# A change to a kernel

A Trainium2 kernel in Tile. Each change is traced through the code before it is run; then its result is given, and at the end why.

## The inputs

From the reference program:

~~~python
kernel_name = 'mk_perceiver_d1_seqx_r2_420c5b'
~~~

The reference program's inputs, by name, type and shape:

~~~text
x: float32 [8, 64, 512]
ctx_1024: float32 [8, 1601, 512]
L0_xattn_Wq: float32 [512, 512]
L0_xattn_Wk: float32 [512, 512]
L0_xattn_Wv: float32 [512, 512]
L0_xattn_gru_wih: float32 [1536, 512]
L0_xattn_gru_whh: float32 [1536, 512]
L0_xattn_gru_bih: float32 [1536]
L0_xattn_gru_bhh: float32 [1536]
L0_xattn_slot_norm_w: float32 [512]
L0_xattn_input_norm_w: float32 [512]
L0_attn_Wqkv: float32 [1536, 512]
L0_attn_bqkv: float32 [1536]
L0_attn_Wo: float32 [512, 512]
L0_attn_bo: float32 [512]
L0_ffn_router_w: float32 [512, 8]
L0_ffn_router_b: float32 [8]
L0_ffn_routed_w1: float32 [8, 512, 256]
L0_ffn_routed_w3: float32 [8, 512, 256]
L0_ffn_routed_w2: float32 [8, 256, 512]
L0_ffn_shared_w1: float32 [2, 512, 256]
L0_ffn_shared_w3: float32 [2, 512, 256]
L0_ffn_shared_w2: float32 [2, 256, 512]
~~~

## The kernel

This version passes the check below.

~~~python
from contextlib import ExitStack
import concourse.bass as bass
import concourse.tile as tile
from concourse import mybir
from concourse.bass import ts
from concourse.masks import make_identity
from concourse._compat import with_exitstack
F32 = mybir.dt.float32
I32 = mybir.dt.int32
AF = mybir.ActivationFunctionType
ALU = mybir.AluOpType
AX = mybir.AxisListType
P = 128
D = 512
DC = D // P
B, S = 8, 64
NPAIR = B * S // P
M = 1601
MT = 12
TAIL = M - MT * P
NMT = MT + 1
ITERS = 3
HEADS, HD = 16, 32
E, E_SH, HF = 8, 2, 256
TOP = 2
DX = D + 2
NB_MOST = 12
NB = (TOP * B * S + E * (P - 1)) // P
RSQRT_SEED = 0x5F3759DF
GW = 4 * P
GROUPS = tuple((lo, min(lo + GW, M)) for lo in range(0, M, GW))
NG = M // GW
@with_exitstack
def perceiver_kernel(
    ctx: ExitStack,
    tc: tile.TileContext,
    x, ctxp, wq, wk, wv, wihT, whhT, bih, bhh, snw, inw,
    wqkvT, bqkv, woT, bo,
    rw, rb, w1, w3, w2, sw1, sw3, sw2,
    out,
):
    nc = tc.nc
    const = ctx.enter_context(tc.tile_pool(name="const", bufs=1))
    big = ctx.enter_context(tc.tile_pool(name="big", bufs=1))
    small = ctx.enter_context(tc.tile_pool(name="small", bufs=3))
    ps = ctx.enter_context(tc.tile_pool(name="ps", bufs=4, space=bass.MemoryType.PSUM))
    dram = ctx.enter_context(
        tc.tile_pool(name="dram", bufs=1, space=bass.MemoryType.DRAM)
    )
    phase = ctx.enter_context(ExitStack())
    def phase_pool(name):
        phase.close()
        return phase.enter_context(tc.tile_pool(name=name, bufs=1, reuse_waits="tile"))
    SLOTS = {"w": (7, NPAIR * DX), "nat": (5, 4 * D), "ctxT": (5, 4 * D)}
    def chunk(name, tag="w"):
        bufs, width = SLOTS[tag]
        return big.tile([P, width], F32, tag=tag, name=name, bufs=bufs)
    def chunk3(name, tag="w", a=DC):
        return chunk(name, tag)[:, :2048].rearrange("p (a f) -> p a f", a=a)
    def bank(name, tag="ring"):
        return ps.tile([P, 512], F32, tag=tag, name=name)
    copies = [0]
    def evacuate(dst, src):
        copies[0] += 1
        if copies[0] % 2:
            nc.vector.tensor_copy(dst, src)
        else:
            nc.scalar.copy(dst, src)
    def rsqrt(dst, v, n, name):
        nc.vector.tensor_scalar(
            dst.bitcast(I32), v.bitcast(I32), 1, None, ALU.logical_shift_right
        )
        nc.vector.tensor_scalar(
            dst.bitcast(I32), dst.bitcast(I32), -1.0, float(RSQRT_SEED), ALU.mult, ALU.add
        )
        t = small.tile([P, 2 * NMT], F32, tag="newton", name=f"newton_{name}")[:, :n]
        for _ in range(3):
            nc.vector.tensor_mul(t, dst, dst)
            nc.vector.scalar_tensor_tensor(t, t, -0.5, v, ALU.mult, ALU.mult)
            nc.vector.scalar_tensor_tensor(dst, t, 1.5, dst, ALU.add, ALU.mult)
    ident = const.tile([P, P], F32, name="ident")
    make_identity(nc, ident)
    def transpose4(src, name, rows=P, tag="ring"):
        pt = bank(f"tr_{name}", tag).rearrange("p (c m) -> p c m", c=DC)
        for c in range(DC):
            nc.tensor.transpose(pt[:, c, :rows], src[:rows, ts(c, P)], ident[:rows, :rows])
        return pt[:, :, :rows]
    xall = const.tile([P, NPAIR, D], F32, name="xall")
    def queue(dst, src):
        return tc.keep_in_program_order(nc.sync.dma_start(dst, src))
    def load_w(src, j, name, eng=None, dst=None):
        t = chunk3(name) if dst is None else dst
        issue = eng if eng is queue else eng.dma_start
        issue(t, src[:, ts(j, 512)].rearrange("(c p) f -> p c f", p=P))
        return t
    wq_s, wk_s = chunk3("wq", "nat"), chunk3("wk", "nat")
    for c in range(DC):
        nc.scalar.dma_start(wq_s[:, c, :], wq[ts(c, P), :])
        queue(wk_s[:, c, :], wk[ts(c, P), :])
    snw_s = const.tile([P, DC], F32, name="snw_s")
    inw_s = const.tile([P, DC], F32, name="inw_s")
    with nc.allow_non_contiguous_dma(reason="two short vectors onto partitions"):
        nc.gpsimd.dma_start(snw_s, snw.rearrange("(c p) -> p c", p=P))
        nc.gpsimd.dma_start(inw_s, inw.rearrange("(c p) -> p c", p=P))
    queue(xall, x.rearrange("(t p) d -> p t d", p=P))
    qscale = const.tile([P, DC], F32, name="qscale")
    nc.vector.tensor_scalar_mul(qscale, inw_s, float(D) ** -0.5)
    rw_s = const.tile([P, DC, E], F32, name="rw_s")
    nc.gpsimd.dma_start(rw_s, rw.rearrange("(c p) e -> p c e", p=P))
    wih_s = [chunk3("wih_0"), chunk3("wih_1")]
    wvv = load_w(wv, 0, "wv", queue)
    load_w(wihT, 0, "wih_0", queue, wih_s[0])
    rb_b = const.tile([P, E], F32, name="rb_b")
    nc.gpsimd.dma_start(rb_b, rb.partition_broadcast(P))
    ones = const.tile([P, 1], F32, name="ones")
    nc.gpsimd.memset(ones, 1.0)
    def matmul4(dst, lhsT, rhs, start=True, stop=True):
        for c in range(DC):
            nc.tensor.matmul(
                dst, lhsT=lhsT(c), rhs=rhs(c),
                start=start and c == 0, stop=stop and c == DC - 1,
            )
    pw = [bank(f"pwqk_{dc}") for dc in range(DC)]
    for c in range(DC):
        for dc in range(DC):
            nc.tensor.matmul(
                pw[dc], lhsT=wq_s[:, c, ts(dc, P)], rhs=wk_s[:, c, :],
                start=c == 0, stop=c == DC - 1,
            )
    def layernorm(src, name, n=1):
        mv = small.tile([P, NPAIR, 2], F32, tag="mv", name=f"mv_{name}")
        for i in range(n):
            st = small.tile([P, 6], F32, tag="bnst", name=f"bnst_{name}_{i}")
            nc.vector.bn_stats(st, src[:, i, :])
            nc.vector.bn_aggr(mv[:, i, :], st)
        v = small.tile([P, NPAIR], F32, tag="lnv", name=f"lnv_{name}")[:, :n]
        r = small.tile([P, NPAIR], F32, tag="lnr", name=f"lnr_{name}")[:, :n]
        nc.vector.tensor_scalar_add(v, mv[:, :n, 1], 1e-5)
        rsqrt(r, v, n, f"ln_{name}")
        return mv, r
    def normalised(dst, src, mv, r, i):
        nc.vector.tensor_scalar(
            dst, src, mv[:, i, 0:1], r[:, i : i + 1], ALU.subtract, ALU.mult
        )
    mv0, r0 = layernorm(xall, "in", NPAIR)
    kept = [
        [
            dram.tile([P, DC * (hi - lo)], F32, name=f"kept_{b}_{g}")
            for g, (lo, hi) in enumerate(GROUPS)
        ]
        for b in range(B)
    ]
    rms_of, inv_of = {}, {}
    lead = [(t, it) for t in (0, 2) for it in range(ITERS)]
    trail = [(t, it) for t in (1, 3) for it in range(ITERS)]
    stages = [("X", lead[0]), ("X", trail[0]), ("Y", lead[0])]
    for n in range(1, len(lead)):
        stages += [("X", lead[n]), ("Y", trail[n - 1]), ("X", trail[n]), ("Y", lead[n])]
    stages.append(("Y", trail[-1]))
    HW = 2 * D
    tiles = {}
    places = {"nat": [], "ctxT": []}
    held = {"tail": 0, "tailT": 0}
    plan = {tag: [] for tag in (*places, *held)}
    BUFS = {"tail": 2, "tailT": 2}
    def widen(tag, n):
        for i in range(n):
            c = chunk(f"ring_{tag}_{len(tiles)}_{i}", tag)
            places[tag] += [c[:, :HW], c[:, HW : 2 * HW]]
    for pos, (half, (t, it)) in enumerate(stages):
        if half == "Y" or it == 0:
            for k in range(MT // 2):
                for j in range(2):
                    plan["nat"].append((pos, ("row", half, t, it, j, k)))
            for j in range(2):
                plan["tail"].append((pos, ("row", half, t, it, j, MT // 2)))
        if half == "X":
            kind = "col" if it else "made"
            for g in range(NG):
                for ch in range(2):
                    for j in range(2):
                        plan["ctxT"].append((pos, (kind, half, t, it, j, g, ch)))
            for j in range(2):
                plan["tailT"].append((pos, (kind, half, t, it, j, NG)))
    def by_chunk(ct):
        return ct.rearrange("p (c m) -> p c m", m=GW)
    def tail_columns(name):
        return big.tile(
            [P, DC * TAIL], F32, tag="tailT", name=f"pT_{name}", bufs=BUFS["tailT"]
        )
    def load(tag, key):
        kind, half, t, it, j, k = key[:6]
        b, name = 2 * t + j, f"{2 * t + j}_{k}_{half}{it}"
        if tag == "ctxT":
            ct = places[tag].pop(0)
            queue(ct, kept[b][k][:, ts(key[6], HW)])
            tiles[key] = ct
        elif tag == "tailT":
            held[tag] += 1
            ct = tail_columns(name)
            queue(ct, kept[b][k])
            tiles[key] = ct
        elif tag == "nat":
            c = places[tag].pop(0)
            src = ctxp[b, : MT * P, :].rearrange("(p i) d -> p i d", i=MT)
            queue(c.rearrange("p (a f) -> p a f", a=2), src[:, 2 * k : 2 * k + 2, :])
            tiles[key] = c
        else:
            held[tag] += 1
            tl = big.tile([P, D], F32, tag="tail", name=f"tail_{name}", bufs=BUFS["tail"])
            queue(tl[:TAIL], ctxp[b, MT * P :, :])
            tiles[key] = tl
    def pump():
        while True:
            ready = [
                (q[0][0], tag) for tag, q in plan.items()
                if q and q[0][1][0] != "made"
                and (places[tag] if tag in places else held[tag] < BUFS[tag])
            ]
            if not ready:
                return
            tag = min(ready)[1]
            load(tag, plan[tag].pop(0)[1])
    def made(tag, t, j, *which):
        key = ("made", "X", t, 0, j, *which)
        n = next(i for i, (_, k) in enumerate(plan[tag]) if k == key)
        assert all(k[0] == "made" for _, k in plan[tag][:n])
        plan[tag].pop(n)
        if tag in places:
            ct = places[tag].pop(0)
        else:
            held[tag] += 1
            ct = tail_columns(f"{2 * t + j}_a")
        tiles[key] = ct
        return ct
    def done(tag, *tiles):
        if tag in places:
            places[tag] += tiles
        else:
            held[tag] -= len(tiles)
        pump()
    def row_tile(half, t, it, j, i):
        c = tiles[("row", half, t, it, j, i // 2)]
        return c[:, ts(i % 2, D)] if i < MT else c[:TAIL]
    def row_used(half, t, it, j, i):
        c = tiles[("row", half, t, it, j, i // 2)]
        if i == MT:
            done("tail", c)
        elif i % 2:
            done("nat", c)
    def prepare(t):
        ss = small.tile([P, NMT, 2], F32, tag="pss", name=f"pss_{t}", bufs=4)
        nc.gpsimd.memset(ss, 0.0)
        for g, (lo, hi) in enumerate(GROUPS):
            for j in range(2):
                b = 2 * t + j
                if g < NG:
                    ct = [made("ctxT", t, j, g, ch) for ch in range(2)]
                    parts = [by_chunk(c) for c in ct]
                else:
                    ct = [made("tailT", t, j, g)]
                    c3 = ct[0].rearrange("p (c m) -> p c m", c=DC)
                    parts = [c3[:, ts(ch, 2), :] for ch in range(2)]
                for i in range(lo // P, (hi + P - 1) // P):
                    src = row_tile("X", t, 0, j, i)
                    k = src.shape[0]
                    pt = transpose4(src, f"p_{b}_{i}", k, "gate")
                    cols = slice(i * P - lo, i * P - lo + k)
                    nc.vector.tensor_copy(parts[0][:, :, cols], pt[:, :2, :])
                    nc.scalar.copy(parts[1][:, :, cols], pt[:, 2:, :])
                    nc.scalar.activation(
                        src, src, AF.Square, accum_out=ss[:k, i, j : j + 1]
                    )
                    row_used("X", t, 0, j, i)
                for ch, c in enumerate(ct):
                    dst = kept[b][g][:, ts(ch, HW)] if g < NG else kept[b][g]
                    nc.gpsimd.dma_start(dst, c)
            yield g
        v = small.tile([P, NMT, 2], F32, tag="pv", name=f"pv_{t}", bufs=2)
        nc.vector.tensor_scalar(v, ss, 1.0 / D, 1e-6, ALU.mult, ALU.add)
        ri = const.tile([P, NMT, 2], F32, name=f"inv_{t}")
        flat = "p i j -> p (i j)"
        rsqrt(ri.rearrange(flat), v.rearrange(flat), 2 * NMT, f"p_{t}")
        rms = const.tile([P, NMT, 2], F32, name=f"rms_{t}")
        nc.vector.tensor_mul(rms, v, ri)
        inv_of[t], rms_of[t] = ri, rms
    bq_t = const.tile([P, 3 * HEADS], F32, name="bq_t")
    b_i = const.tile([P, 3 * D], F32, name="b_i")
    b_hn = const.tile([P, D], F32, name="b_hn")
    nc.gpsimd.dma_start(b_i, bih.partition_broadcast(P))
    nc.gpsimd.dma_start(b_hn, bhh[2 * D :].partition_broadcast(P))
    work = phase_pool("slot_work")
    widen("nat", SLOTS["nat"][0] - 2)
    widen("ctxT", SLOTS["ctxT"][0])
    pump()
    load_w(wihT, 1, "wih_1", queue, wih_s[1])
    wih_2 = []
    for c, tag in enumerate(("r", "z", "sT", "quT")):
        w = work.tile([P, D], F32, tag=tag, name=f"wih_2_{c}", bufs=1 if c < 2 else 2)
        queue(w, wihT[ts(c, P), 2 * D :])
        wih_2.append(w)
    wqk = chunk3("wqk")
    for dc in range(DC):
        if dc % 2:
            nc.vector.tensor_scalar_mul(wqk[:, dc, :], pw[dc], snw_s[:, dc : dc + 1])
        else:
            nc.scalar.mul(wqk[:, dc, :], pw[dc], snw_s[:, dc : dc + 1])
    b_h = work.tile([P, NMT * P], F32, tag="wide", name="b_h", bufs=3)[:, : 2 * D]
    nc.gpsimd.dma_start(b_h, bhh[: 2 * D].partition_broadcast(P))
    nc.vector.tensor_add(b_i[:, : 2 * D], b_i[:, : 2 * D], b_h)
    slots_of, sT_of = {}, {}
    def attend(t, it, first=lambda g: None, behind_q=lambda: None):
        n = f"{t}_{it}"
        slots = slots_of[t]
        sT = work.tile([P, DC, P], F32, tag="sT", name=f"sT_{n}", bufs=2)
        nc.vector.tensor_copy(sT, transpose4(slots, f"s_{n}"))
        sT_of[t] = sT
        ss = small.tile([P, 1], F32, tag="sss", name=f"sss_{n}")
        q = work.tile([P, D], F32, tag="nat", name=f"q_{n}", bufs=2)
        nc.scalar.activation(q, slots, AF.Square, accum_out=ss)
        nc.vector.tensor_scalar(ss, ss, 1.0 / D, 1e-6, ALU.mult, ALU.add)
        ri = small.tile([P, 1], F32, tag="sri", name=f"sri_{n}")
        pq = bank(f"pq_{n}")
        matmul4(pq, lambda c: sT[:, c, :], lambda c: wqk[:, c, :])
        behind_q()
        nc.scalar.copy(q, pq)
        rsqrt(ri, ss, 1, f"s_{n}")
        qT = work.tile([P, DC, P], F32, tag="quT", name=f"qT_{n}", bufs=2)
        nc.vector.tensor_mul(
            qT, transpose4(q, f"q_{n}"), qscale.unsqueeze(2).to_broadcast([P, DC, P])
        )
        raw = work.tile([P, NMT * P], F32, tag="wide", name=f"raw_{n}", bufs=3)
        for g, (lo, hi) in enumerate(GROUPS):
            first(g)
            sc = bank(f"sc_{n}_{g}")[:, : hi - lo]
            kind = "col" if it else "made"
            for c in range(DC):
                ct = [
                    tiles[(kind, "X", t, it, j, g, *((c // 2,) if g < NG else ()))]
                    for j in range(2)
                ]
                for j in range(2):
                    cols = (
                        by_chunk(ct[j])[:, c % 2, :] if g < NG
                        else ct[j].rearrange("p (c m) -> p c m", c=DC)[:, c, :]
                    )
                    nc.tensor.matmul(
                        sc[j * S : (j + 1) * S, :], lhsT=qT[:, c, ts(j, S)], rhs=cols,
                        start=c == 0, stop=c == DC - 1,
                    )
                if g < NG and c % 2:
                    done("ctxT", *ct)
                elif g == NG and c == DC - 1:
                    done("tailT", *ct)
            nc.scalar.mul(raw[:, lo:hi], sc, ri)
        e = work.tile([P, NMT * P], F32, tag="wide", name=f"e_{n}", bufs=3)
        mx = small.tile([P, 2 * NMT], F32, tag="mx", name=f"mx_{n}")
        sm = small.tile([P, 2 * NMT], F32, tag="sm", name=f"sm_{n}")
        inv = inv_of[t].rearrange("p i j -> p (i j)")
        rms = rms_of[t].rearrange("p i j -> p (i j)")
        part = work.tile([P, P], F32, tag="part", name=f"part_{n}", bufs=2)
        def softmax(lo):
            hi = min(lo + 4, NMT)
            k = P if lo < MT else TAIL
            pt = bank(f"tr_e_{n}_{lo}")[:k, : (hi - lo) * P]
            for i in range(lo, hi):
                nc.tensor.transpose(pt[:, ts(i - lo, P)], raw[:, i * P : i * P + k], ident)
            yield
            r, w = slice(2 * lo, 2 * hi), 2 * (hi - lo)
            def rows3(v):
                return v.rearrange("p (r k) -> p r k", k=S)
            def wide(v):
                return v[:k, r].unsqueeze(2).to_broadcast([k, w, S])
            ee = rows3(e[:k, lo * P : hi * P])
            mxr, smr = mx[:k, r], sm[:k, r]
            nc.vector.reduce_max(mxr, rows3(pt), axis=AX.X)
            nc.vector.tensor_sub(ee, rows3(pt), wide(mx))
            nc.vector.tensor_mul(ee, ee, wide(inv))
            nc.scalar.activation(ee, ee, AF.Exp)
            nc.vector.reduce_sum(smr, ee, axis=AX.X)
            nc.vector.reciprocal(smr, smr)
            nc.vector.tensor_mul(smr, smr, inv[:k, r])
            nc.vector.tensor_mul(ee, ee, wide(sm))
            prod = raw[:k, lo * P : hi * P]
            nc.gpsimd.tensor_mul(rows3(prod), ee, wide(rms))
            if hi - lo > 1:
                nc.gpsimd.tensor_add(prod[:, : 2 * P], prod[:, : 2 * P], prod[:, 2 * P :])
                one = part if lo == 0 else prod[:, :P]
                nc.gpsimd.tensor_add(one, prod[:, :P], prod[:, P : 2 * P])
            if lo:
                nc.gpsimd.tensor_add(part[:k], part[:k], prod[:, :P])
        for lo in (0, 4):
            for _ in softmax(lo):
                pass
        late = [softmax(lo) for lo in range(8, NMT, 4)]
        return (e.rearrange("p (i k) -> p i k", k=P), part), late
    def recur(t, it, js=(0, 1, 2), banks=None):
        n = f"{t}_{it}"
        if banks is None:
            banks = [bank(f"{g}_{n}", "gate") for g in ("pr", "pz", "phn", "pxn")]
        for j in js:
            matmul4(
                banks[j], lambda c: sT_of[t][:, c, :], lambda c: whh_s[j][:, c, :],
                stop=j == 2,
            )
        return banks
    def update(t, it, att, banks=None, late=()):
        n = f"{t}_{it}"
        e, part = att
        slots = slots_of[t]
        H = D // 2
        pu, rs = bank(f"pu_{n}"), bank(f"rs_{n}")
        for i in range(NMT):
            k = P if i < MT else TAIL
            for j in range(2):
                nc.tensor.matmul(
                    pu[j * S : (j + 1) * S, :],
                    lhsT=e[:k, i, ts(j, S)], rhs=row_tile("Y", t, it, j, i),
                    start=i == 0, stop=i == MT,
                )
                row_used("Y", t, it, j, i)
        tc.keep_in_program_order(
            nc.tensor.matmul(rs[:, :1], lhsT=part, rhs=ones, start=True, stop=True)
        )
        pr, pz, phn, pxn = banks or recur(t, it)
        cs = small.tile([P, 1], F32, tag="cs", name=f"cs_{n}")
        nc.vector.tensor_scalar_add(cs, rs[:, :1], 1e-6)
        nc.vector.reciprocal(cs, cs)
        upd = work.tile([P, D], F32, tag="nat", name=f"upd_{n}", bufs=2)
        nc.vector.tensor_scalar_mul(upd[:, :H], pu[:, :H], cs)
        nc.scalar.mul(upd[:, H:], pu[:, H:], cs)
        for part_of_it in late:
            next(part_of_it)
        uT = work.tile([P, DC, P], F32, tag="quT", name=f"uT_{n}", bufs=2)
        tr_u = transpose4(upd, f"u_{n}")
        half = DC // 2
        nc.vector.tensor_copy(uT[:, :half], tr_u[:, :half])
        nc.scalar.copy(uT[:, half:], tr_u[:, half:])
        for part_of_it in late:
            for _ in part_of_it:
                pass
        for j, pg in enumerate((pr, pz, pxn)):
            matmul4(
                pg, lambda c: uT[:, c, :], lambda c: wvi[j][:, c, :], start=j == 2
            )
        r = work.tile([P, D], F32, tag="r", name=f"r_{n}")
        z = work.tile([P, D], F32, tag="z", name=f"z_{n}")
        new = work.tile([P, D], F32, tag="slots", name=f"slots_{t}_{it + 1}", bufs=4)
        nc.vector.tensor_add(new, phn, b_hn)
        nc.vector.tensor_add(r, pr, b_i[:, :D])
        nc.scalar.activation(r, r, AF.Tanh, scale=0.5)
        nc.vector.tensor_add(z, pz, b_i[:, D : 2 * D])
        nc.scalar.activation(z, z, AF.Tanh, scale=0.5)
        nc.vector.scalar_tensor_tensor(new, r, 1.0, new, ALU.add, ALU.mult)
        nc.vector.scalar_tensor_tensor(r, new, 0.5, pxn, ALU.mult, ALU.add)
        nc.vector.tensor_add(r, r, b_i[:, 2 * D :])
        nc.scalar.activation(r, r, AF.Tanh)
        nc.vector.tensor_sub(new, slots, r)
        nc.vector.scalar_tensor_tensor(new, z, 1.0, new, ALU.add, ALU.mult)
        nc.vector.scalar_tensor_tensor(new, new, 0.5, r, ALU.mult, ALU.add)
        slots_of[t] = new
        if it == ITERS - 1:
            add = nc.vector if (t, it) == trail[-1] else nc.gpsimd
            add.tensor_add(xall[:, t, :], xall[:, t, :], new)
    wvi = [chunk3(f"wvi_{j}") for j in range(3)]
    whh_s, wvi_done = [], []
    def fold_values(j):
        for dc in range(DC):
            pw = bank(f"pwvi_{j}_{dc}")
            matmul4(
                pw, lambda c: wvv[:, c, ts(dc, P)],
                lambda c: wih_s[j][:, c, :] if j < 2 else wih_2[c],
            )
            nc.scalar.mul(wvi[j][:, dc, :], pw, inw_s[:, dc : dc + 1])
    def start_group(g):
        if g % 2:
            return
        for n in (g, g + 1):
            next(columns)
            if g == 0 and not wvi_done:
                fold_values(n)
        if g == 0 and not wvi_done:
            whh_s.extend(load_w(whhT, j, f"whh_{j}", queue) for j in range(2))
        if g:
            for _ in columns:
                pass
    att, begun, late = {}, {}, ()
    for pos, (half, (t, it)) in enumerate(stages[:-1]):
        if pos == 1:
            fold_values(2)
            wvi_done.append(True)
            whh_s.append(load_w(whhT, 2, "whh_2", queue))
        if half == "Y":
            update(t, it, att.pop(t), begun.pop((t, it), None), late)
            late = ()
            continue
        if it == 0:
            slots_of[t] = work.tile([P, D], F32, tag="slots", name=f"slots_{t}_0", bufs=4)
            normalised(slots_of[t], xall[:, t, :], mv0, r0, t)
            columns = prepare(t)
            if pos == 0:
                widen("nat", 2)
                pump()
            att[t], late = attend(t, it, start_group)
            if stages[pos + 1][0] == "X":
                for part_of_it in late:
                    for _ in part_of_it:
                        pass
                late = ()
            continue
        other = stages[pos + 1][1]
        begun[other] = recur(*other, (0, 2))
        att[t], late = attend(t, it, behind_q=lambda: recur(*other, (1,), begun[other]))
    NI = 8
    A = 4
    scale = float(HD) ** -0.5
    bq_n = work.tile([P, P], F32, tag="part", name="bq_n", bufs=2)[: 3 * HEADS]
    bq_n = bq_n.rearrange("n (q c) -> n q c", q=4)
    for q in range(4):
        queue(bq_n[:, q, :], bqkv.rearrange("(n c) -> n c", c=HD))
    wqkv_s = [
        load_w(wqkvT, j, f"wqkv_{j}", queue, chunk3(f"wqkv_{j}", "ctxT")) for j in range(3)
    ]
    wo_s = load_w(woT, 0, "wo", queue, chunk3("wo", "ctxT"))
    pb = bank("tr_bq")
    nc.tensor.transpose(
        pb[:, : 3 * HEADS], bq_n.rearrange("n q c -> n (q c)"), ident[: 3 * HEADS, : 3 * HEADS]
    )
    nc.vector.tensor_copy(bq_t, pb[:, : 3 * HEADS])
    heads_of, vn_of, psc_of, po_of = {}, {}, {}, {}
    def attn_qkv(t, mv, r, i, tag):
        hx = work.tile([P, D], F32, tag="nat", name=f"ha_{t}", bufs=2)
        normalised(hx, xall[:, t, :], mv, r, i)
        hT = work.tile([P, DC, P], F32, tag="quT", name=f"haT_{t}", bufs=2)
        nc.scalar.copy(hT, transpose4(hx, f"ha_{t}"))
        heads = chunk(f"heads_{t}", tag)
        tr = []
        for j in range(3):
            pp = bank(f"pqkv_{t}_{j}")
            matmul4(pp, lambda c: hT[:, c, :], lambda c: wqkv_s[j][:, c, :])
            blk = work.tile([P, D], F32, tag="slots", name=f"qkvT_{t}_{j}", bufs=4)
            nc.vector.transpose(blk, pp)
            re = heads[:, ts(j, D)].rearrange("p (i g a) -> p i g a", i=NI, a=A)
            bias = bq_t[:, ts(j, HEADS)].unsqueeze(2).unsqueeze(3)
            nc.gpsimd.tensor_add(
                re.rearrange("p i g a -> p g i a"),
                blk.rearrange("p (g i a) -> p g i a", g=HEADS, a=A),
                bias.to_broadcast([P, HEADS, NI, A]),
            )
            tr.append(re.rearrange("p i g a -> p i (g a)"))
        pv = bank(f"pv_{t}").rearrange("p (i c) -> p i c", i=4)
        for ip in range(4):
            nc.tensor.transpose(
                pv[:, ip, :], tr[2][:, 2 * ip : 2 * ip + 2, :].rearrange("p i s -> p (i s)"),
                ident,
            )
        if t % 2 == 0:
            wide = work.tile([P, NMT * P], F32, tag="wide", name=f"vn_{t}", bufs=3)
            vn_of[t], vn_of[t + 1] = (
                wide[:, ts(h, D)].rearrange("p (i c) -> p i c", i=4) for h in range(2)
            )
        nc.scalar.copy(vn_of[t], pv)
        heads_of[t] = tr
    def attn_scores(tp):
        psc = [
            bank(f"psc_{tp}_{q}", "gate").rearrange("p (i t) -> p i t", t=64) for q in range(4)
        ]
        for h in range(2):
            qT, kT, _ = heads_of[2 * tp + h]
            for i in range(NI):
                for q in range(4):
                    r = slice(q * 32, (q + 1) * 32)
                    nc.tensor.matmul(
                        psc[q][h * 64 : h * 64 + 64, i, :],
                        lhsT=qT[r, i, :], rhs=kT[r, i, :], start=True, stop=True,
                    )
        psc_of[tp] = psc
    def attn_softmax(tp):
        psc = psc_of[tp]
        po = po_of[tp] = [
            bank(f"po_{tp}_{par}").rearrange("p (h s) -> p h s", h=2) for par in range(2)
        ]
        for q in range(4):
            mx = small.tile([P, NI], F32, tag="amx", name=f"amx_{tp}_{q}", bufs=2)
            nc.vector.reduce_max(mx, psc[q], axis=AX.X)
            e = work.tile([P, NI, 64], F32, tag="sT", name=f"ae_{tp}_{q}", bufs=2)
            nc.vector.tensor_sub(e, psc[q], mx.unsqueeze(2).to_broadcast([P, NI, 64]))
            nc.scalar.activation(e, e, AF.Exp, scale=scale)
            sm = small.tile([P, NI], F32, tag="asm", name=f"asm_{tp}_{q}", bufs=2)
            nc.vector.reduce_sum(sm, e, axis=AX.X)
            nc.vector.reciprocal(sm, sm)
            nc.vector.tensor_mul(e, e, sm.unsqueeze(2).to_broadcast([P, NI, 64]))
            pt = bank(f"pat_{tp}_{q}").rearrange("p (i s) -> p i s", i=4)
            for ip in range(4):
                nc.tensor.transpose(
                    pt[:, ip, :],
                    e[:, 2 * ip : 2 * ip + 2, :].rearrange("p i s -> p (i s)"),
                    ident,
                )
            eT = work.tile([P, 4, P], F32, tag="nat", name=f"aeT_{tp}_{q}", bufs=2)
            nc.scalar.copy(eT, pt)
            for ip in range(4):
                for h in range(2):
                    for par in range(2):
                        r = slice(par * 64, par * 64 + 64)
                        nc.tensor.matmul(
                            po[par][q * 32 : q * 32 + 32, h, ts(ip, 64)],
                            lhsT=vn_of[2 * tp + h][r, ip, ts(q, 32)],
                            rhs=eT[r, ip, ts(h, 64)],
                            start=True, stop=True,
                        )
    def attn_out(tp):
        po = po_of[tp]
        for h in range(2):
            t = 2 * tp + h
            oT = work.tile([P, HEADS, 4, 2, A], F32, tag="slots", name=f"oT_{t}", bufs=4)
            for par in range(2):
                copy = (nc.vector.tensor_copy, nc.scalar.copy)[par]
                copy(
                    oT[:, :, :, par, :].rearrange("p g i a -> p i g a"),
                    po[par][:, h, :].rearrange("p (i g a) -> p i g a", i=4, a=A),
                )
            on = work.tile([P, D], F32, tag="nat", name=f"on_{t}", bufs=2)
            nc.vector.transpose(on, oT.rearrange("p g i r a -> p (g i r a)"))
            onT = work.tile([P, DC, P], F32, tag="quT", name=f"onT_{t}", bufs=2)
            nc.scalar.copy(onT, transpose4(on, f"on_{t}"))
            pp = bank(f"pwo_{t}")
            matmul4(pp, lambda c: onT[:, c, :], lambda c: wo_s[:, c, :])
            nc.vector.tensor_add(xall[:, t, :], pp, xall[:, t, :])
    NT = NPAIR * P
    HC = HF // P
    lg = const.tile([P, NPAIR, E], F32, name="lg")
    def load_expert(n, tags, wa, wb, wc, behind=lambda inst: inst):
        up = chunk3(f"up_{n}", tags[0])
        behind(queue(up[:, :, :HF], wa.rearrange("(c p) f -> p c f", p=P)))
        queue(up[:, :, HF:], wb.rearrange("(c p) f -> p c f", p=P))
        dn = chunk(f"dn_{n}", tags[1])[:, : HC * D].rearrange("p (c f) -> p c f", c=HC)
        queue(dn, wc.rearrange("(c p) f -> p c f", p=P))
        return up, dn
    def ffn_norm(tp):
        mv, r = layernorm(xall[:, 2 * tp : 2 * tp + 2, :], f"ffn_{tp}", 2)
        for h in range(2):
            t = 2 * tp + h
            normalised(rows_h[:, t, :D], xall[:, t, :], mv, r, h)
            nc.scalar.copy(hT[:, :, ts(t, P)], transpose4(rows_h[:, t, :D], f"hf_{t}"))
            nc.gpsimd.tensor_copy(rows_of[1][:, t, :D], rows_h[:, t, :D])
        for h in range(2):
            t = 2 * tp + h
            pl = bank(f"pl_{t}")
            matmul4(pl[:, :E], lambda c: hT[:, c, ts(t, P)], lambda c: rw_s[:, c, :])
            nc.vector.tensor_add(lg[:, t, :], pl[:, :E], rb_b)
    def gated(dst, th, pa, pb):
        nc.scalar.activation(th, pa, AF.Tanh, scale=0.5)
        nc.vector.scalar_tensor_tensor(th, th, 1.0, pa, ALU.add, ALU.mult)
        nc.vector.scalar_tensor_tensor(dst, th, 0.5, pb, ALU.mult, ALU.mult)
    def shared_up(e, tp, tags):
        up = shared[e][0]
        n = f"s{e}_{tp}"
        cols = ts(tp, 2 * P)
        g = chunk(f"g_{n}", tags[1])[:, :D] if tags[1] in SLOTS else work.tile(
            [P, D], F32, tag=tags[1], name=f"g_{n}", bufs=3
        )
        g = g.rearrange("p (c m) -> p c m", c=HC)
        for hc in range(HC):
            pab = bank(f"pab_{n}_{hc}")
            pa, pb = pab[:, : 2 * P], pab[:, 2 * P :]
            matmul4(pa, lambda c: up[:, c, ts(hc, P)], lambda c: hT[:, c, cols])
            matmul4(pb, lambda c: up[:, c, ts(HC + hc, P)], lambda c: hT[:, c, cols])
            th = work.tile([P, D], F32, tag=tags[0], name=f"th_{n}_{hc}")[:, : 2 * P]
            gated(g[:, hc, :], th, pa, pb)
        return g
    def shared_down(e, tp, g, at=lambda add: add()):
        dn = shared[e][1]
        for h in range(2):
            t = 2 * tp + h
            py = bank(f"py_s{e}_{tp}_{h}")
            for hc in range(HC):
                nc.tensor.matmul(
                    py, lhsT=g[:, hc, ts(h, P)], rhs=dn[:, hc, :],
                    start=hc == 0, stop=hc == HC - 1,
                )
            at(lambda t=t, py=py: tc.keep_in_program_order(
                nc.vector.tensor_add(xall[:, t, :], py, xall[:, t, :])
            ))
    mv, r = layernorm(xall[:, :2, :], "att_01", 2)
    attn_qkv(0, mv, r, 0, "w")
    attn_qkv(1, mv, r, 1, "ctxT")
    update(*trail[-1], att.pop(trail[-1][0]))
    attn_scores(0)
    mv, r = layernorm(xall[:, 2:3, :], "att_2")
    attn_qkv(2, mv, r, 0, "nat")
    bo_b = big.tile([P, D], F32, tag="tail", name="bo_b", bufs=BUFS["tail"])
    queue(bo_b, bo.partition_broadcast(P))
    for t in range(3):
        nc.gpsimd.tensor_add(xall[:, t, :], xall[:, t, :], bo_b)
    xbuf = dram.tile([NB * P, DX], F32, name="xbuf")
    back = dram.tile([TOP * NPAIR * P, D], F32, name="back")
    zeros = chunk("zeros")[:, :DX]
    nc.gpsimd.memset(zeros, 0.0)
    nc.gpsimd.memset(zeros[:, D : D + 1].bitcast(I32), TOP * NPAIR * P)
    tc.keep_in_program_order(nc.gpsimd.dma_start(
        xbuf.rearrange("(b p) d -> p b d", p=P),
        zeros.unsqueeze(1).to_broadcast([P, NB, DX]),
    ))
    hT = chunk3("hT")
    rows_of = []
    for i in range(TOP):
        rows = chunk(f"rows_{i}")[:, : NPAIR * DX].rearrange("p (t d) -> p t d", d=DX)
        nc.gpsimd.iota(
            rows[:, :, D].bitcast(I32), pattern=[[P, NPAIR]], base=i * NPAIR * P,
            channel_multiplier=1,
        )
        rows_of.append(rows)
    rows_h = rows_of[0]
    shared = [
        load_expert(f"s{e}", ("w", "nat"), sw1[e], sw3[e], sw2[e]) for e in range(E_SH)
    ]
    room = big.tile([P, D], F32, tag="tail", name="room", bufs=BUFS["tail"])
    taken = [0]
    def part_of(*shape):
        n = shape[0] * shape[-1] if len(shape) > 1 else shape[0]
        lo = taken[0]
        taken[0] += n
        v = room[:, lo : lo + n]
        return v.rearrange("p (t e) -> p t e", e=shape[-1]) if len(shape) > 1 else v
    before, every, numbers = part_of(P), part_of(P), part_of(NB)
    rank, base = part_of(NPAIR, E), part_of(NPAIR, E)
    sums = [part_of(E + E) for _ in range(4)]
    nc.gpsimd.memset(room, 0.0)
    nc.gpsimd.memset(before, 1.0)
    nc.gpsimd.affine_select(
        out=before, in_=before, compare_op=ALU.is_ge, fill=0.0, base=-1,
        pattern=[[1, P]], channel_multiplier=-1,
    )
    nc.gpsimd.memset(every, 1.0)
    for n in range(NB):
        nc.gpsimd.memset(numbers[:, n : n + 1], float(n))
    for e in range(E):
        nc.gpsimd.memset(rank[:, :, e : e + 1], float(E - e))
    attn_softmax(0)
    mv, r = layernorm(xall[:, 3:4, :], "att_3")
    attn_qkv(3, mv, r, 0, "nat")
    nc.gpsimd.tensor_add(xall[:, 3, :], xall[:, 3, :], bo_b)
    attn_scores(1)
    attn_out(0)
    attn_softmax(1)
    ffn_norm(0)
    attn_out(1)
    g_00 = shared_up(0, 0, ("z", "nat"))
    ffn_norm(1)
    work = phase_pool("ffn_work")
    def const_tile(shape, name, dtype=F32):
        return work.tile(shape, dtype, tag=name, name=name)
    def e_tile(name):
        return const_tile([P, NPAIR, E], name)
    def row(name, dtype=F32):
        return const_tile([P, NPAIR], name, dtype)
    def wide(v):
        return v.unsqueeze(2).to_broadcast([P, NPAIR, E])
    hot, top = [], []
    left = lg
    for i in range(TOP):
        m = row(f"top{i}")
        nc.vector.reduce_max(m, left, axis=AX.X)
        o = e_tile(f"hot{i}")
        nc.vector.tensor_tensor(o, left, wide(m), ALU.is_equal)
        nc.vector.tensor_mul(o, o, rank)
        first = row(f"first{i}")
        nc.vector.reduce_max(first, o, axis=AX.X)
        nc.vector.tensor_tensor(o, o, wide(first), ALU.is_equal)
        hot.append(o)
        top.append(m)
        if i == 0:
            left = e_tile("left")
            nc.vector.scalar_tensor_tensor(left, o, -3.0e38, lg, ALU.mult, ALU.add)
    picked = e_tile("picked")
    nc.vector.tensor_add(picked, hot[0], hot[1])
    sums_00 = []
    shared_down(0, 0, g_00, sums_00.append)
    pc = bank("counts")
    flat = "p t e -> p (t e)"
    nc.tensor.matmul(
        pc[:, : NPAIR * E], lhsT=before, rhs=picked.rearrange(flat), start=True, stop=True
    )
    nc.tensor.matmul(
        pc[:, NPAIR * E : 2 * NPAIR * E], lhsT=every, rhs=picked.rearrange(flat),
        start=True, stop=True,
    )
    tot = e_tile("tot")
    nc.vector.tensor_copy(tot.rearrange(flat), pc[:, NPAIR * E : 2 * NPAIR * E])
    for t in range(1, NPAIR):
        nc.vector.tensor_add(base[:, t, :], base[:, t - 1, :], tot[:, t - 1, :])
    count = const_tile([P, E], "count")
    nc.vector.tensor_add(count, base[:, NPAIR - 1, :], tot[:, NPAIR - 1, :])
    blocks = sums[0][:, E:]
    nc.vector.tensor_scalar(blocks, count, 0.0, None, ALU.is_gt)
    for n in range(1, NT // P):
        nc.vector.scalar_tensor_tensor(
            blocks, count, float(n * P), blocks, ALU.is_gt, ALU.add
        )
    for i, shift in enumerate((1, 2, 4)):
        nc.vector.tensor_add(
            sums[i + 1][:, E:], sums[i][:, E:], sums[i][:, E - shift : 2 * E - shift]
        )
    end, begin = sums[3][:, E:], sums[3][:, E - 1 : 2 * E - 1]
    owner = const_tile([P, NB, E], "owner")
    nc.vector.tensor_tensor(
        owner, end.unsqueeze(1).to_broadcast([P, NB, E]),
        numbers.unsqueeze(2).to_broadcast([P, NB, E]), ALU.is_le,
    )
    own = const_tile([P, NB], "own")
    nc.vector.reduce_sum(own, owner, axis=AX.X)
    nc.vector.tensor_scalar(own, own, float(E - 1), None, ALU.min)
    own_i = const_tile([P, NB], "own_i", I32)
    nc.vector.tensor_copy(own_i, own)
    used = const_tile([P, 1], "used", I32)
    nc.vector.tensor_copy(used, end[:, E - 1 :])
    nc.vector.tensor_add(base.rearrange(flat), base.rearrange(flat), pc[:, : NPAIR * E])
    nc.vector.scalar_tensor_tensor(
        base, begin.unsqueeze(1).to_broadcast([P, NPAIR, E]), float(P), base,
        ALU.mult, ALU.add,
    )
    place = []
    for i in range(TOP):
        nc.vector.tensor_mul(hot[i], hot[i], base)
        at = row(f"at{i}")
        nc.vector.reduce_sum(at, hot[i], axis=AX.X)
        at_i = row(f"place{i}", I32)
        nc.vector.tensor_copy(at_i, at)
        place.append(at_i)
    g1, g2 = (rows[:, :, D + 1] for rows in rows_of)
    nc.vector.tensor_sub(g2, top[1], top[0])
    nc.scalar.activation(g2, g2, AF.Exp)
    nc.vector.tensor_scalar_add(g1, g2, 1.0)
    nc.vector.reciprocal(g1, g1)
    nc.vector.tensor_mul(g2, g2, g1)
    sent = []
    for t in range(NPAIR):
        for i in range(TOP):
            at = bass.IndirectOffsetOnAxis(ap=place[i][:, t : t + 1], axis=0)
            s = nc.gpsimd.indirect_dma_start(
                out=xbuf[:], out_offset=at, in_=rows_of[i][:, t, :], in_offset=None
            )
            if sent:
                tc.declare_no_dep(s.ins, group="sent", reason="rows of distinct places")
            tc.add_to_no_dep_group("sent", s.ins)
            sent.append(s)
    def behind(inst, those, reason="rows of the blocks"):
        for s in those:
            tc.add_manual_dep(
                inst.ins, s.ins.name,
                mybir.DependencyInfo(
                    mybir.DependencyClass.Sync, mybir.DependencyReason.DATA
                ),
                reason=reason,
            )
    def behind_sent(inst):
        behind(inst, sent)
    for add in sums_00:
        add()
    def block_up(n):
        xb = work.tile([P, DX], F32, tag="xb", name=f"xb_{n}", bufs=6)
        behind_sent(nc.gpsimd.dma_start(xb, xbuf[ts(n, P), :]))
        e = nc.sync.value_load(own_i[0:1, n : n + 1], min_val=0, max_val=E - 1)
        up, dn = load_expert(
            f"b{n}", ("ctxT", ("nat", "w")[n % 2]), *(w[bass.ds(e, 1)].rearrange("o d f -> (o d) f") for w in (w1, w3, w2)),
            *([behind_sent] if n == 1 else []),
        )
        xT = work.tile([P, DC, P], F32, tag="xT", name=f"xT_{n}", bufs=3)
        evacuate(xT, transpose4(xb[:, :D], f"xb_{n}"))
        pab = bank(f"pab_{n}", "gate")
        matmul4(pab, lambda c: xT[:, c, :], lambda c: up[:, c, :])
        th = work.tile([P, HF], F32, tag="thb", name=f"th_{n}", bufs=2)
        g = work.tile([P, HF], F32, tag="gb", name=f"g_{n}", bufs=2)
        gated(g, th, pab[:, :HF], pab[:, HF:])
        return xb, g, dn
    def block_down(n, xb, g, dn):
        pt = bank(f"tr_g_{n}")[:, :HF].rearrange("p (c m) -> p c m", c=HC)
        for c in range(HC):
            nc.tensor.transpose(pt[:, c, :], g[:, ts(c, P)], ident)
        gT = work.tile([P, HC, P], F32, tag="gT", name=f"gT_{n}", bufs=2)
        nc.vector.tensor_copy(gT, pt)
        py = bank(f"py_{n}", "gate")
        for c in range(HC):
            nc.tensor.matmul(
                py, lhsT=gT[:, c, :], rhs=dn[:, c, :], start=c == 0, stop=c == HC - 1
            )
        y = work.tile([P, D], F32, tag="y", name=f"y_{n}", bufs=3)
        nc.scalar.mul(y, py, xb[:, D + 1 :])
        s = nc.gpsimd.indirect_dma_start(
            out=back[:], in_=y, in_offset=None,
            out_offset=bass.IndirectOffsetOnAxis(ap=xb[:, D : D + 1].bitcast(I32), axis=0),
            bounds_check=TOP * NPAIR * P - 1, oob_is_err=False,
        )
        if n < NB_MOST:
            if returned:
                tc.declare_no_dep(s.ins, group="returned", reason="rows of distinct places")
            tc.add_to_no_dep_group("returned", s.ins)
            returned.append(s)
    returned = []
    later = []
    for e, tp in ((0, 1), (1, 0), (1, 1)):
        later.append((e, tp, shared_up(e, tp, ("th", "g"))))
        if e == 0:
            shared_down(*later.pop())
    def run_blocks(lo, hi):
        up_next = block_up(lo)
        for n in range(lo, hi):
            now = up_next
            if n + 1 < hi:
                up_next = block_up(n + 1)
            block_down(n, *now)
    run_blocks(0, 4)
    _, (total,) = nc.values_load_multi_w_load_instructions(
        used[0:1, 0:1], min_val=E, max_val=NB, bass_reorder=False
    )
    run_blocks(4, NB_MOST)
    with tc.If(total > NB_MOST):
        run_blocks(NB_MOST, NB)
    for part in later:
        shared_down(*part)
    for t in (1, 0, 3, 2):
        y2 = chunk(f"back_{t}", "ctxT")[:, : TOP * D].rearrange("p (i d) -> p i d", i=TOP)
        behind(
            queue(y2, back.rearrange("(i t p) d -> p t i d", t=NPAIR, p=P)[:, t]),
            returned, "results of the blocks",
        )
        parts = [y2[:, 0, :]]
        if t % 2:
            parts.append(y2[:, 1, :])
        else:
            nc.gpsimd.tensor_add(y2[:, 0, :], y2[:, 0, :], y2[:, 1, :])
        for y in parts:
            tc.keep_in_program_order(
                nc.vector.tensor_add(xall[:, t, :], xall[:, t, :], y)
            )
        nc.scalar.dma_start(out[ts(t, P), :], xall[:, t, :])
def kernel(**inputs):
    import numpy as np
    import concourse.bacc as bacc
    from concourse.bass_utils import run_bass_kernel_spmd as run
    given = {k: np.asarray(v) for k, v in inputs.items()}
    xa = {k[len("L0_xattn_"):]: v for k, v in given.items() if k.startswith("L0_xattn_")}
    at = {k[len("L0_attn_"):]: v for k, v in given.items() if k.startswith("L0_attn_")}
    ff = {k[len("L0_ffn_"):]: v for k, v in given.items() if k.startswith("L0_ffn_")}
    def by_kind(w):
        return np.moveaxis(w.reshape(HEADS, 3, HD, -1), 1, 0).reshape(w.shape)
    arrays = {
        "x": given["x"].reshape(B * S, D),
        "ctxp": given["ctx_1024"],
        "wq": xa["Wq"], "wk": xa["Wk"], "wv": xa["Wv"],
        "wihT": xa["gru_wih"].T, "whhT": xa["gru_whh"].T,
        "bih": xa["gru_bih"], "bhh": xa["gru_bhh"],
        "snw": xa["slot_norm_w"], "inw": xa["input_norm_w"],
        "wqkvT": by_kind(at["Wqkv"]).T, "bqkv": by_kind(at["bqkv"]),
        "woT": at["Wo"].T, "bo": at["bo"],
        "rw": ff["router_w"], "rb": ff["router_b"],
        "w1": ff["routed_w1"], "w3": ff["routed_w3"], "w2": ff["routed_w2"],
        "sw1": ff["shared_w1"], "sw3": ff["shared_w3"], "sw2": ff["shared_w2"],
    }
    arrays = {k: np.ascontiguousarray(v) for k, v in arrays.items()}
    nc = bacc.Bacc("TRN2", target_bir_lowering=False, num_devices=1)
    args = [
        nc.dram_tensor(f"in_{k}", v.shape, mybir.dt.from_np(v.dtype), kind="ExternalInput").ap()
        for k, v in arrays.items()
    ]
    out = nc.dram_tensor("out", (B * S, D), F32, kind="ExternalOutput").ap()
    with tile.TileContext(nc) as tc:
        perceiver_kernel(tc, *args, out)
    r = run(nc, [{f"in_{k}": v for k, v in arrays.items()}], core_ids=[0])
    return np.asarray(r.results[0]["out"]).reshape(B, S, D)
~~~

## The check

Each version is built for the chip and then run in the instruction-level simulator with its race detector on. The run must end, and the outputs must be finite and agree with the reference within bounds. A version can fail by a data race, a semaphore race, a deadlock, NaN or inf, wrong values, a read of memory that it has not written, or a refusal by the build. The simulator fills memory that was never written with NaN and refuses most reads of bytes that still belong to an earlier tile. Tile gives a tile its slot at its first write; tiles of one tag take their slots in the order in which the code first writes them, while other ready work may be reordered; a deadlock over slots is found when the kernel is built.

## Change 1, to the kernel above

~~~diff
--- before.py
+++ after.py
@@ -159,28 +159,30 @@
     stages.append(("Y", trail[-1]))
     HW = 2 * D
     tiles = {}
-    places = {"nat": [], "ctxT": []}
+    places = []
     held = {"tail": 0, "tailT": 0}
-    plan = {tag: [] for tag in (*places, *held)}
+    plan = {tag: [] for tag in ("ring", *held)}
     BUFS = {"tail": 2, "tailT": 2}
     def widen(tag, n):
         for i in range(n):
             c = chunk(f"ring_{tag}_{len(tiles)}_{i}", tag)
-            places[tag] += [c[:, :HW], c[:, HW : 2 * HW]]
+            places.extend([c[:, :HW], c[:, HW : 2 * HW]])
     for pos, (half, (t, it)) in enumerate(stages):
-        if half == "Y" or it == 0:
-            for k in range(MT // 2):
+        kind = "col" if it else "made"
+        for g in range(NG):
+            for k in range(2):
                 for j in range(2):
-                    plan["nat"].append((pos, ("row", half, t, it, j, k)))
-            for j in range(2):
+                    if half == "Y" or it == 0:
+                        key = ("row", half, t, it, j, 2 * g + k)
+                        plan["ring"].append((pos, key))
+            for ch in range(2):
+                for j in range(2):
+                    if half == "X":
+                        plan["ring"].append((pos, (kind, half, t, it, j, g, ch)))
+        for j in range(2):
+            if half == "Y" or it == 0:
                 plan["tail"].append((pos, ("row", half, t, it, j, MT // 2)))
-        if half == "X":
-            kind = "col" if it else "made"
-            for g in range(NG):
-                for ch in range(2):
-                    for j in range(2):
-                        plan["ctxT"].append((pos, (kind, half, t, it, j, g, ch)))
-            for j in range(2):
+            if half == "X":
                 plan["tailT"].append((pos, (kind, half, t, it, j, NG)))
     def by_chunk(ct):
         return ct.rearrange("p (c m) -> p c m", m=GW)
@@ -191,53 +193,54 @@
     def load(tag, key):
         kind, half, t, it, j, k = key[:6]
         b, name = 2 * t + j, f"{2 * t + j}_{k}_{half}{it}"
-        if tag == "ctxT":
-            ct = places[tag].pop(0)
-            queue(ct, kept[b][k][:, ts(key[6], HW)])
-            tiles[key] = ct
-        elif tag == "tailT":
+        if tag == "tailT":
             held[tag] += 1
             ct = tail_columns(name)
             queue(ct, kept[b][k])
-            tiles[key] = ct
-        elif tag == "nat":
-            c = places[tag].pop(0)
+        elif tag == "tail":
+            held[tag] += 1
+            ct = big.tile([P, D], F32, tag="tail", name=f"tail_{name}", bufs=BUFS["tail"])
+            queue(ct[:TAIL], ctxp[b, MT * P :, :])
+        elif kind == "col":
+            ct = places.pop(0)
+            queue(ct, kept[b][k][:, ts(key[6], HW)])
+        else:
+            ct = places.pop(0)
             src = ctxp[b, : MT * P, :].rearrange("(p i) d -> p i d", i=MT)
-            queue(c.rearrange("p (a f) -> p a f", a=2), src[:, 2 * k : 2 * k + 2, :])
-            tiles[key] = c
-        else:
-            held[tag] += 1
-            tl = big.tile([P, D], F32, tag="tail", name=f"tail_{name}", bufs=BUFS["tail"])
-            queue(tl[:TAIL], ctxp[b, MT * P :, :])
-            tiles[key] = tl
+            queue(ct.rearrange("p (a f) -> p a f", a=2), src[:, 2 * k : 2 * k + 2, :])
+        tiles[key] = ct
+    def next_load(tag):
+        free = len(places) if tag == "ring" else BUFS[tag] - held[tag]
+        for n, (pos, key) in enumerate(plan[tag]):
+            if n >= free:
+                return None
+            if key[0] != "made":
+                return pos, tag, n
+        return None
     def pump():
         while True:
-            ready = [
-                (q[0][0], tag) for tag, q in plan.items()
-                if q and q[0][1][0] != "made"
-                and (places[tag] if tag in places else held[tag] < BUFS[tag])
-            ]
+            ready = [r for r in map(next_load, plan) if r]
             if not ready:
                 return
-            tag = min(ready)[1]
-            load(tag, plan[tag].pop(0)[1])
+            _, tag, n = min(ready)
+            load(tag, plan[tag].pop(n)[1])
     def made(tag, t, j, *which):
         key = ("made", "X", t, 0, j, *which)
         n = next(i for i, (_, k) in enumerate(plan[tag]) if k == key)
         assert all(k[0] == "made" for _, k in plan[tag][:n])
         plan[tag].pop(n)
-        if tag in places:
-            ct = places[tag].pop(0)
+        if tag == "ring":
+            ct = places.pop(0)
         else:
             held[tag] += 1
             ct = tail_columns(f"{2 * t + j}_a")
         tiles[key] = ct
         return ct
-    def done(tag, *tiles):
-        if tag in places:
-            places[tag] += tiles
+    def done(tag, *those):
+        if tag == "ring":
+            places.extend(those)
         else:
-            held[tag] -= len(tiles)
+            held[tag] -= len(those)
         pump()
     def row_tile(half, t, it, j, i):
         c = tiles[("row", half, t, it, j, i // 2)]
@@ -247,7 +250,7 @@
         if i == MT:
             done("tail", c)
         elif i % 2:
-            done("nat", c)
+            done("ring", c)
     def prepare(t):
         ss = small.tile([P, NMT, 2], F32, tag="pss", name=f"pss_{t}", bufs=4)
         nc.gpsimd.memset(ss, 0.0)
@@ -255,7 +258,7 @@
             for j in range(2):
                 b = 2 * t + j
                 if g < NG:
-                    ct = [made("ctxT", t, j, g, ch) for ch in range(2)]
+                    ct = [made("ring", t, j, g, ch) for ch in range(2)]
                     parts = [by_chunk(c) for c in ct]
                 else:
                     ct = [made("tailT", t, j, g)]
@@ -291,7 +294,7 @@
     nc.gpsimd.dma_start(b_hn, bhh[2 * D :].partition_broadcast(P))
     work = phase_pool("slot_work")
     widen("nat", SLOTS["nat"][0] - 2)
-    widen("ctxT", SLOTS["ctxT"][0])
+    widen("ctxT", SLOTS["nat"][0] - 2)
     pump()
     load_w(wihT, 1, "wih_1", queue, wih_s[1])
     wih_2 = []
@@ -299,6 +302,7 @@
         w = work.tile([P, D], F32, tag=tag, name=f"wih_2_{c}", bufs=1 if c < 2 else 2)
         queue(w, wihT[ts(c, P), 2 * D :])
         wih_2.append(w)
+    widen("ctxT", SLOTS["ctxT"][0] - SLOTS["nat"][0] + 2)
     wqk = chunk3("wqk")
     for dc in range(DC):
         if dc % 2:
@@ -349,7 +353,7 @@
                         start=c == 0, stop=c == DC - 1,
                     )
                 if g < NG and c % 2:
-                    done("ctxT", *ct)
+                    done("ring", *ct)
                 elif g == NG and c == DC - 1:
                     done("tailT", *ct)
             nc.scalar.mul(raw[:, lo:hi], sc, ri)
~~~

### Trace

1. The diff, in order.
- Plan hunk: `places` becomes one list shared by "nat" and "ctxT" chunk halves. The plan keeps "ring", "tail" and "tailT"; ring entries go per g as four rows, then four columns.
- `load` hunk: a "ring" key pops any free half, for a row or a column. `next_load` may look past "made" entries while `n < free`.
- `made`, `done`, `row_used`: they use "ring".
- Start-up: `widen("ctxT", 3)`, `pump()`, and later `widen("ctxT", 2)`. `widen("nat", 3)` and the later `widen("nat", 2)` stay.
- `attend`: its column halves go back through `done("ring", *ct)`.

2. Shapes. `SLOTS` gives both tags width 2048. A half is HW = 1024 floats. A row pair is `[P, 2, 512]` = 1024, and a column half is 2 x GW = 1024. `by_chunk` yields two chunks of 512 from any half. Both uses fit both kinds of chunk, and the space does not grow.

3. Start-up by hand. Places: 6 + 6 = 12. Ring plan at pos 0: R4 M4 R4 M4 R4 M4. Four rows load (free 8). The next row is at n = 4, below free at 8, 7, 6 and 5, so four more load (free 4). The next row is at n = 8 and stops. The widen adds 4 (free 8), then `widen("nat", 2)` adds 4 (free 12), and the pump loads the four rows of g = 2, leaving free 8. `columns = prepare(t)` is a generator, so nothing in it has run yet. At the first `made`, no row precedes the key and 8 halves are free. The assert holds.

4. Can `places.pop(0)` in `made` meet an empty list later? Trip g = 0, j = 0: two popped (free 6), two row halves returned (free 8), with 10 made entries ahead. j = 1: free 6, then 8, made 8; the row of pos 1 at n = 8 waits. Trip g = 1, j = 0: free 6, made 6, two returned, two rows load, free 6. j = 1: free 4, made 4, two returned, two rows load. A load at n needs free > n, so the n made entries ahead keep a half each. Trip g = 2 uses the four remaining. Each `made` therefore finds a place.

5. Could a row or column be missing from `tiles` when used? `update` consumes rows k then j and `attend` columns g, ch, j, which is the plan's order within each; `prepare` takes the four rows of a g, which stand together in the plan, j then k. If the earliest remaining entry is a load and any half is free, `pump` loads it. Pos 1 starts with its 12 rows loaded or their places available, as at pos 0. No KeyError follows.

6. Could a column load read `kept` before it is written? The columns of t = 0 come at pos 3, and between them and pos 0 lie all of pos 1 and pos 2. For t = 2, its X at it = 1 lies behind Y of trail, X of t = 3 and Y of t = 2, 36 rows in all, more than 20 halves. The writes to `kept` are traced first, and tile tracking orders the loads behind them.

7. First-write order of the chunks. Pops are FIFO and widened chunks are appended, so ring chunks of each tag are first written in creation order. The last two "nat" chunks take the slots of `wq_s` and `wk_s`, last read by the `pwqk` matmuls traced earlier. No cycle arises there.

8. Which later code takes "ctxT" slots? After the loop over `stages[:-1]` stand `load_w(wqkvT, j, ..., chunk3(f"wqkv_{j}", "ctxT"))` for three j, `chunk3("wo", "ctxT")`, and then `attn_qkv(1, mv, r, 1, "ctxT")` with `heads_1`. That makes five chunks for five slots, all traced before `update(*trail[-1], att.pop(trail[-1][0]))`. Question: are all five ring chunks of that tag released without this last update?

9. In the old code the ctxT halves held only columns, and the last X stage ended before these lines, so all five were released. In the new code the stages end X(3,2), Y(2,2), Y(3,2). During Y(2,2) each `done("ring", c)` pumps, and the only ring entries left are the 12 row pairs of Y(3,2). With 20 halves in all and Y(2,2)'s halves returned, all 12 get loaded before the loop ends, and none is read until the last update. The "nat" chunks supply only 5 x 2 = 10 halves. At least two of the 12 therefore sit in "ctxT" halves, so at least one ctxT chunk is still to be read.

10. Does anything let the update go ahead? The release of that chunk depends on all its accessors, among them the `pu` matmuls of Y(3,2), `rhs=row_tile("Y", t, it, j, i)`. At most four ctxT slots can be free, so the fifth user, `heads_1`, cannot get its first write. `pv = bank("pv_1")` is first written by transposes of `tr[2][...]`, a view of `heads_1`. It has tag "ring" in PSUM. `pu = bank(f"pu_{n}")` has the same tag and is written later in the code. Tiles of one tag are first written in code order, so `pu` waits for `pv_1`, `pv_1` for `heads_1`, `heads_1` for a ctxT slot, and that slot for the matmuls into `pu`.

11. Could reordering break the cycle? Moving ready work does not help, as the matmuls that would release the slot write the very bank held back by the tag order. `heads_1` cannot go elsewhere, since its tag is fixed by the call. If several ctxT chunks hold rows, even `wqkv_0` to `wqkv_2` or `wo` are short of a slot, and the cycle closes earlier, at `pqkv_0_j` or at the ordered `queue` loads. The pigeonhole count needs no knowledge of which halves were taken.

12. Other places. `heads_2` and `heads_3` use "nat" after the last update, so they add no cycle. `tail` and `tailT` keep 2 slots each and their held counts. Reuse of halves by row and column loads is an overlap on one tile, which tile tracking orders.

13. Weighing. The start-up, the reservation of made entries and the column order close. The slot cycle of steps 9 and 10 holds on every schedule and is met when the kernel is built, before any simulation. The forecast is a deadlock over the "ctxT" slots between `heads_1` (or an earlier weight chunk) and the rows of the final update.

Verdict before the run: it deadlocks (chance of passing: 4 in 100).

### Result

The version deadlocked.

~~~text
DeadlockException: Deadlock detected!
Tile wqkv_0_4345 (needed by I-4346, InstDMACopy from kernel.py::90) is waiting for a slot of tag 'ctxT' of pool 'big' (bufs=5); all of that tag's slots are held by ring_ctxT_0_0_194, ring_ctxT_0_1_195, ring_ctxT_0_2_196, ring_ctxT_10_0_218, ring_ctxT_10_1_219.
If the tiles on a line above must be live at the same time, raise bufs= for their tag or give some of them another tag.
  line 972, in kernel: with tile.TileContext(nc) as tc:
~~~

## Trying a fix

Steps 8, 9 and 11 found this: `wqkv_0_4345` finds all five "ctxT" slots held by ring chunks, since the final update's rows were loaded into any free half. Those 12 rows must take only "nat" halves; every earlier stage may keep sharing all 20.

~~~diff
--- before.py
+++ after.py
@@ -160,5 +160,5 @@
     HW = 2 * D
     tiles = {}
-    places = []
+    places, nat_halves = [], []
     held = {"tail": 0, "tailT": 0}
     plan = {tag: [] for tag in ("ring", *held)}
@@ -167,5 +167,8 @@
         for i in range(n):
             c = chunk(f"ring_{tag}_{len(tiles)}_{i}", tag)
-            places.extend([c[:, :HW], c[:, HW : 2 * HW]])
+            halves = [c[:, :HW], c[:, HW : 2 * HW]]
+            places.extend(halves)
+            if tag == "nat":
+                nat_halves.extend(halves)
     for pos, (half, (t, it)) in enumerate(stages):
         kind = "col" if it else "made"
@@ -191,4 +194,10 @@
             [P, DC * TAIL], F32, tag="tailT", name=f"pT_{name}", bufs=BUFS["tailT"]
         )
+    def usable(key):
+        last = key[1:4] == ("Y", *trail[-1])
+        return [
+            n for n, c in enumerate(places)
+            if not last or any(c is h for h in nat_halves)
+        ]
     def load(tag, key):
         kind, half, t, it, j, k = key[:6]
@@ -206,5 +215,5 @@
             queue(ct, kept[b][k][:, ts(key[6], HW)])
         else:
-            ct = places.pop(0)
+            ct = places.pop(usable(key)[0])
             src = ctxp[b, : MT * P, :].rearrange("(p i) d -> p i d", i=MT)
             queue(ct.rearrange("p (a f) -> p a f", a=2), src[:, 2 * k : 2 * k + 2, :])
@@ -216,5 +225,5 @@
                 return None
             if key[0] != "made":
-                return pos, tag, n
+                return (pos, tag, n) if tag != "ring" or usable(key) else None
         return None
     def pump():
~~~

All readers of the five ring "ctxT" chunks are now traced before `wqkv_0`, so its slot no longer depends on the last update. Ten final row pairs fit the "nat" halves; the last two load when `row_used` returns the first two, as in the kernel before the change. No space is added. The new risk is a half lost to the identity test or a second ordering fault hidden so far; both look small. Chance of passing: 88 in 100.

The patched version passed the check.

The run confirms that the build orders the version and that the race detector and the values hold; the patched version was not run on a chip. The patch cures the fault: `usable` keeps the last stage's row pairs out of the "ctxT" halves. It gives up their prefetch there, so at most ten are loaded before the last update, while every other stage shares all 20 halves. No hunk was tested alone.

## Why change 1 failed

Two rules decide: tiles of one tag are first written in code order, as the check says, and a slot is free only after the last access to its tile. `update(*trail[-1], ...)` is written after `wqkv_0`. The matmuls into `pqkv_0_0` read `wqkv_0`, and `pqkv_0_0` comes ahead of `pu` in the PSUM tag "ring", which closes the circle. Before the change, separate `places` lists kept row pairs in "nat" halves, so no "ctxT" chunk waited for the last update.

On a chip. The build stops while the instructions are being ordered, so no program exists and nothing reaches a chip.

The trace in hindsight. The forecast was right. Steps 9 and 10 decided it: 12 row pairs against 10 "nat" halves, then the order from `heads_1` through `pv_1` to `pu`. One detail of step 9 is false: the 12 row pairs are not all left when Y(2,2) begins. With 20 halves, 12 of them holding the rows of Y(2,2), eight pairs of Y(3,2) are loaded by the end of X(3,2), and Y(2,2) pumps only the last four. The count of 12 against 10 does not change. Step 4 leaves out the column halves that `attend` returns after trips g = 0 and g = 1: eight halves, not four, are free when trip g = 2 starts, which only adds room. Step 10's "At most four" free ctxT slots is a bound; the message shows none free and stops at `wqkv_0`, the earlier closing that step 11 allowed through `pqkv_0_j`. Step 11's other route, "the ordered `queue` loads", is a guess: the last update's ring rows are queued before `wqkv_0`, and no printed line closes a cycle there alone. The name `ring_ctxT_10_0_218` agrees with step 3: eight row loads plus two tails make ten `tiles` at the second widen. The failing build left the later column order unrun. The patched version keeps that order and passed, which bears out steps 3 to 6 for the check.

To carry over. When loads that had their own slots are pooled with another tag's slots, list the tiles of that tag written before the last reader of the prefetched data, and count whether the prefetch can spill into those slots. Then look for any order that makes that reader wait for those tiles, such as the first-write order of a tag, in SBUF or in PSUM, or a kept program order. Here it was a PSUM tag.
